# A change to a kernel

A Trainium2 kernel in raw Bass. Each change is traced through the code before it is run; then its result is given, and at the end why.

## The inputs

From the reference program:

~~~python
kernel_name = 'mk_xattn_seq_d2_seqx_r8_557a71'
~~~

The reference program's inputs, by name, type and shape:

~~~text
x: float32 [2, 512, 160]
ctx_2048: float32 [2, 154, 256]
fside_S_0: float32 [512]
L0_xattn_W_q: float32 [160, 160]
L0_xattn_W_k: float32 [256, 160]
L0_xattn_W_v: float32 [256, 160]
L0_xattn_W_k_ip: float32 [256, 160]
L0_xattn_W_v_ip: float32 [256, 160]
L0_xattn_W_out: float32 [160, 160]
L0_xattn_b_out: float32 [160]
L1_xattn_a1_wq: float32 [160, 1280]
L1_xattn_a1_wk: float32 [160, 1280]
L1_xattn_a1_wv: float32 [160, 1280]
L1_xattn_a1_wo: float32 [1280, 160]
L1_xattn_a1_bo: float32 [160]
L1_xattn_a2_wq: float32 [160, 1280]
L1_xattn_a2_wk: float32 [256, 1280]
L1_xattn_a2_wv: float32 [256, 1280]
L1_xattn_a2_wo: float32 [1280, 160]
L1_xattn_a2_bo: float32 [160]
L1_xattn_ff_w1: float32 [160, 1280]
L1_xattn_ff_b1: float32 [1280]
L1_xattn_ff_w2: float32 [640, 160]
L1_xattn_ff_b2: float32 [160]
L1_xattn_ln1_g: float32 [160]
L1_xattn_ln1_b: float32 [160]
L1_xattn_ln2_g: float32 [160]
L1_xattn_ln2_b: float32 [160]
L1_xattn_ln3_g: float32 [160]
L1_xattn_ln3_b: float32 [160]
~~~

## The kernel

This version passes the check below. Parts that the changes do not touch are left out, as marked.

~~~python
import concourse.bass as bass
from concourse import mybir
from contextlib import ExitStack
B, S, C = 2, 512, 160
T, E = 154, 256
NIP = 4
TT = T - NIP
HEADS = 20
P = 128
QT = S // P
NT = B * QT
N = B * S
CT = C - P
KC = S // P
EC = E // P
D0 = C // HEADS
D1 = 64
PAIRS = HEADS // 2
G4 = HEADS // 4
FF = 4 * C
FCH = FF // P
TXTAIL = TT - P
TTAIL = T - P
PW = 160
RHS = TT + D0 + NIP
RHT = TXTAIL + D0 + NIP
# ... lines 27 to 31 left out
SEM_SCALE = 0.5
def cross_attention_block_kernel(nc, A, out):
# ... lines 34 to 36 left out
    AX = mybir.AxisListType
    x, ctx_in = A["x"], A["ctx_2048"]
    with ExitStack() as stack:
        def sb(name, shape, dt=F32):
            return stack.enter_context(nc.sbuf_tensor(name, shape, dt))
        def sem(name):
            return stack.enter_context(nc.semaphore(name))
# ... lines 44 to 48 left out
        ident = sb("ident", [P, P])
        X = sb("X", [P, NT, C])
        nTm, nTt = sb("nTm", [P, N]), sb("nTt", [3 * CT, N])
# ... lines 52 to 56 left out
        smask = sb("smask", [P, QT])
        cm, ct = sb("cm", [P, B, E]), sb("ct", [TTAIL, B, E])
        cT = sb("cT", [P, EC, B, T])
        cT4 = sb("cT4", [P, EC, B, 4, 32])
# ... lines 61 to 68 left out
        def sb0(name, shape, dt=F32):
            return first.enter_context(nc.sbuf_tensor(name, shape, dt))
        wq0, wq0t = sb0("wq0", [P, C]), sb0("wq0t", [CT, C])
        wkv0 = sb0("wkv0", [P, 4, EC, C])
        wo0, wo0t = sb0("wo0", [P, C]), sb0("wo0t", [CT, C])
        wqe, wqet = sb0("wqe", [P, HEADS, 32]), sb0("wqet", [CT, HEADS, 32])
        wke = sb0("wke", [P, 2, EC, HEADS, 32])
        ipn, ips, ipj = sb0("ipn", [B * NIP, E]), sb0("ips", [B * NIP, 4]), sb0("ipj", [B * NIP, E])
# ... lines 77 to 88 stand in the diff
        P0 = sb0("P0", [P, 5, 4, PW])
# ... lines 90 to 96 stand in the diff
        f1 = sb0("f1", [P, NT, HEADS, NIP])
        f2 = sb0("f2", [P, NT, HEADS, NIP])
        FT = sb0("FT", [4 * HEADS, N])
        TX = sb0("TX", [P, NT, HEADS, D0])
        first.close()
        XN = sb("XN", [P, NT, C + 2 * CT])
        nTh, nTl, nT3 = sb("nTh", [P, N], F32R), sb("nTl", [P, N], F32R), sb("nT3", [3 * CT, N], F32R)
# ... lines 104 to 117 left out
        def sba(name, shape, dt=F32R):
# ... lines 119 to 133 left out
        loaded_x, loaded_ctx = sem("loaded_x"), sem("loaded_ctx")
        loaded_w0, loaded_small = sem("loaded_w0"), sem("loaded_small")
        masks_ready = sem("masks_ready")
        spread_ready = sem("spread_ready")
        ip_ready = sem("ip_ready")
        stored = sem("stored")
        ps_ready = sem("ps_ready")
        by_act, by_dve = sem("by_act"), sem("by_dve")
        hi_ready = sem("hi_ready")
        dve_step = sem("dve_step")
        pool_step = sem("pool_step")
        pool_held = sem("pool_held")
        s_ipn = sem("s_ipn")
# ... lines 147 to 158 stand in the diff
        count = {name: sum(e == eng for _, e in USES[:k + 1]) for k, (name, eng) in enumerate(USES)}
        def bank_of(name):
            k = index[name]
            return bank[k % 8] if k < index["n1_m0"] else bank[(k - index["n1_m0"]) % 4]
        def make(pe, name):
            k = index[name]
            if 8 <= k < index["n1_m0"]:
                taken(pe, USES[k - 8][0])
            return bank_of(name)
        def taken(eng, name):
            eng.wait_ge(by_act if USES[index[name]][1] == "act" else by_dve, count[name])
        def made(eng, name):
            eng.wait_ge(ps_ready, index[name] + 1)
            return bank_of(name)
        q0_ready, s0_ready, m0_ready = sem("q0_ready"), sem("s0_ready"), sem("m0_ready")
# ... lines 174 to 179 stand in the diff
                 "kh", "qh", "vh", "misc6", "misc7", "taken6", "taken7")
        at = [{n: sem(f"{n}_{kind}") for n in names} for kind in ("self", "cross")]
        zeroed = sem("zeroed")
        ff_raw, ff_w, ff_g, ff_a, ff_gel, ff_hid = (sem(f"ff_{n}") for n in ("raw", "w", "g", "a", "gel", "hid"))
        ff_out, x_final = sem("ff_out"), sem("x_final")
        def reach(eng, sem_, n):
            if isinstance(n, int) and n <= 0:
# ... lines 187 to 216 left out
        def finish(a, kind, ins):
            ins.then_inc(at[a][f"misc{ {n: bk for n, _, bk in MISC[a]}[kind] }"], 1)
# ... lines 219 to 222 left out
        def take(a, kind, ins):
            ins.then_inc(at[a][f"taken{ {n: bk for n, _, bk in MISC[a]}[kind] }"], 1)
# ... lines 225 to 230 left out
        def _(sp):
            for b in range(B):
                sp.dma_start(cm[:, b, :], ctx_in[b, 0:P, :]).then_inc(loaded_ctx, 16)
                sp.dma_start(ct[:, b, :], ctx_in[b, P:T, :]).then_inc(loaded_ctx, 16)
                sp.dma_start(ipn[b * NIP:(b + 1) * NIP, :], ctx_in[b, TT:T, :]).then_inc(loaded_ctx, 16)
            sp.dma_start(X[:, :, :], x.rearrange("b (t p) c -> p (b t) c", p=P)).then_inc(loaded_x, 16)
            for name, k in W_IN:
                sp.dma_start(wkv0[:, k, :, :], A[name].rearrange("(c p) n -> p c n", p=P)).then_inc(loaded_w0, 16)
            sp.dma_start(wq0[:, :], A["L0_xattn_W_q"][0:P, :]).then_inc(loaded_w0, 16)
            sp.dma_start(wq0t[:, :], A["L0_xattn_W_q"][P:C, :]).then_inc(loaded_w0, 16)
            sp.dma_start(wo0[:, :], A["L0_xattn_W_out"][0:P, :]).then_inc(loaded_w0, 16)
            sp.dma_start(wo0t[:, :], A["L0_xattn_W_out"][P:C, :]).then_inc(loaded_w0, 16)
# ... lines 243 to 256 left out
            def load_pair(i, a):
# ... lines 258 to 262 left out
                for n in ("q", "k", "v"):
                    src = A[f"L1_xattn_{pre}_w{n}"]
                    sp.dma_start(raw[n][:, :], src[0:P, bass.ds(i * P, P)]).then_inc(q["raw"], 16)
                    if src.shape[0] == E:
                        sp.dma_start(rawt[n][:, :], src[P:E, bass.ds(i * P, P)]).then_inc(q["raw"], 16)
# ... lines 268 to 281 left out
            for k in range(3):
                sp.dma_start(f1rawt[k * CT:(k + 1) * CT, :], ff1[P:C, :]).then_inc(ff_raw, 16)
# ... lines 284 to 286 left out
            rows = out.rearrange("b (t p) c -> p (b t) c", p=P)
            for k, t in enumerate(range(0, NT, 3)):
                n = min(3, NT - t)
                sp.wait_ge(x_final, k + 1)
                sp.dma_start(rows[:, t:t + n, :], X[:, t:t + n, :]).then_inc(stored, 16)
            sp.wait_ge(stored, 16 * 3)
        @block.gpsimd
        def _(pool):
            steps = 0
            def hold(sem_, value):
                if isinstance(value, int) and value <= 0:
                    return
                pool.wait_ge(sem_, value)
                pool.sem_inc(pool_held, 1)
            def link(ins):
                nonlocal steps
# ... lines 303 to 333 stand in the diff
                                 .broadcast_to([P, B, HEADS, NIP])).then_inc(ip_ready, 1)
            for c in range(EC):
                for b in range(B):
                    pool.tensor_copy(cT4[:, c, b, :, 0:TTAIL],
                                     cT[:, c, b, P:T].rearrange("p (j n) -> p j n", j=1)
                                     .broadcast_to([P, 4, TTAIL])).then_inc(ip_ready, 1)
            def split_weights(names, q, before):
                for n in names:
                    pool.tensor_copy(wh[n][:, :], raw[n][:, :]).then_inc(q["w"], 1)
                    pool.tensor_copy(w3[n][:, :], rawt[n][0:3 * CT, :]).then_inc(q["w"], 1)
# ... lines 344 to 351 left out
            def weights1(i):
                if inside(i, 0, 1, PAIRS):
                    hold(q["raw"], i * 192 + 192)
                    if not isinstance(i, int) or i > 0:
                        bk, n = shared(0, i - 1, 0, "v")
                        hold(q[f"misc{bk}"], n)
                    split_weights(("q", "k", "v"), q, i * 12)
            weights1(0)
            def queries0(i, n):
                if inside(i, 0, 1, QT):
# ... lines 362 to 367 stand in the diff
                    hold(p0_ready, i * STEPS0 + k + 1)
                    hold(t0_ready, i * STEPS0 + k - 1)
                    pool.tensor_copy(P0t[:, k % 2, :, :], P0[:, k % STEPS0 % 5, :, P:PW]).then_inc(p0t_ready, 1)
            def save0(i, b):
                if inside(i, 0, 1, QT):
                    hold(u0_taken, i * 2 * STEPS0 + 2 * (b + 1) * G4)
# ... lines 374 to 378 left out
            def first_block(i):
                for k in range(STEPS0):
                    tails0(i, k + 2)
                    if k == 0:
                        save0(i - 1, 1)
# ... lines 384 to 390 stand in the diff
            tails0(0, 1)
            sweep(pool, QT, first_block)
            save0(QT - 1, 1)
            pool.wait_ge(loaded_small, 16 * SMALL)
            taken(pool, "x_t1")
            pool.tensor_tensor(X[:, :, :], X[:, :, :], brow[:, 0:1, :].broadcast_to([P, NT, C]), ALU.add)\
# ... lines 397 to 402 left out
            def after_norm(k):
                pool.wait_ge(xn_ready, B * (k + 1))
                pool.tensor_tensor(X[:, :, :], X[:, :, :], brow[:, k + 1:k + 2, :].broadcast_to([P, NT, C]),
                                   ALU.add).then_inc(bias_added, 1)
            def spread(a, i, b):
# ... lines 408 to 414 left out
                pool.tensor_copy(rsp[:, :, :, :], rden[:, b, :, :].rearrange("p t (h o) -> p t h o", o=1)
                                 .broadcast_to([P, QT, 2, D1])).then_inc(q["rsp"], 1)
# ... lines 417 to 423 left out
            def weights2(i):
                if inside(i, 0, 1, PAIRS):
# ... lines 426 to 430 left out
                    for c, src in enumerate((raw, rawt)):
                        pool.tensor_copy(cwk[:, c, :], src["k"][:, :]).then_inc(r["w"], 1)
                    split_weights(("q",), r, i * 6 + 2)
            def value_weights2(i):
                if inside(i, 0, 1, PAIRS):
# ... lines 436 to 439 left out
                    for c, src in enumerate((raw, rawt)):
                        pool.tensor_copy(cwv[:, c, :], src["v"][:, :]).then_inc(r["wv"], 1)
            def tails2(i, k):
                if inside(i, k, 4, 4 * PAIRS):
                    hold(r["p"], i * 8 + 2 * k + 2)
                    hold(r["t"], i * 4 + k - 1)
                    pool.tensor_copy(P2t[:, k % 2, :, :], P2[:, k % 2, :, P:PW]).then_inc(r["pt"], 1)
# ... lines 447 to 485 left out
        def _(act):
            def copy(out_, in_, **kw):
                return act.activation(out_, in_, ACT.Copy, **kw)
            act.wait_ge(square_ready, 1)
            act.activation(ips[:, 3:4], ips[:, 1:2], ACT.Sqrt).then_inc(root_ready, 1)
# ... lines 491 to 504 stand in the diff
                copy(GV[:, b, :, P:TT], ps[:, P:TT].rearrange("p (h t) -> p h t", h=1)
                     .broadcast_to([P, HEADS, TXTAIL]), scale=2.0)
# ... lines 507 to 512 stand in the diff
                v, g = k // G4, k % G4
                reach(act, m0_ready, i * STEPS0 + k + 1)
                reach(act, u0_taken, i * 2 * STEPS0 + 2 * k - 8)
                if g == 0:
                    reach(act, st0_saved, i * 6 + 3 * v - 3)
                for j in range(4):
                    ins = act.activation(P0[:, k % 5, j, 0:TT],
# ... lines 520 to 523 left out
            def evac0(i, k):
# ... lines 525 to 529 left out
                copy(PT0t[:, k % 2, :], bank45[:, 1, 0:P]).then_inc(pt0_ready, 1)
            def first_block(i):
                for k in range(STEPS0):
                    exps0(i, k + 2)
                    evac0(i, k + 1)
            exps0(0, 0)
            exps0(0, 1)
            evac0(0, 0)
# ... lines 538 to 551 stand in the diff
                for b in range(B):
                    act.wait_ge(xn_ready, B * (n - 1) + b + 1)
                    t = slice(b * QT, (b + 1) * QT)
                    copy(XN[:, t, C:C + 2 * CT].rearrange("p t (r c) -> p t r c", r=2),
                         XN[:, t, P:C].rearrange("p t (r c) -> p t r c", r=1).broadcast_to([P, QT, 2, CT]))\
# ... lines 557 to 560 left out
                for b in range(B):
                    cols = slice(b * S, (b + 1) * S)
                    for part, full, high, rows, c in (("m", nTm, nTh, P, o), ("t", nTt, nT3, 3 * CT, o + 2)):
                        ps = made(act, f"n{n}_{part}{b}")
                        for dst in (full, high):
                            ins = act.activation(dst[0:rows, cols], ps[0:rows, :], ACT.Identity,
                                                 scale=gcol[0:rows, c:c + 1], bias=gcol[0:rows, c + 1:c + 2])
                        ins.then_inc(by_act, 1)
            def out_weights(a, i, v):
# ... lines 570 to 573 left out
                copy(wo[:, :], raw["o"][:, :]).then_inc(q["wo"], 1)
# ... lines 575 to 581 left out
            def high1(i, v, kind):
# ... lines 583 to 591 left out
                elif kind == "q":
                    copy(qS[0:64, b, 0, :], ps[0:64, :], scale=D1 ** -0.5)
                    copy(qS[64:P, b, 1, :], ps[64:P, :], scale=D1 ** -0.5).then_inc(q["qh"], 1)
                else:
# ... lines 596 to 599 left out
                    copy(vH[:, b, 1, :, 64:P], ps[:, :, 64:P]).then_inc(q["vh"], 1)
# ... lines 601 to 611 left out
            def high_p(i, k):
                reach(act, q["t"], i * 16 + k + 1)
                reach(act, q["pv"], i * 16 + k - 3)
                copy(pH[:, k % 4, :], bank[2 + k % 2]).then_inc(q["ph"], 1)
# ... lines 616 to 651 left out
            def high2(i, v, kind):
# ... lines 653 to 656 left out
                if kind == "k":
                    copy(k2H[0:64, b, 0, :], ps[0:64, 0:T])
                    copy(k2H[64:P, b, 1, :], ps[64:P, 0:T]).then_inc(r["kh"], 1)
                else:
                    copy(q2H[:, b, :], ps, scale=D1 ** -0.5).then_inc(r["qh"], 1)
# ... lines 662 to 678 left out
            for c in range(FCH):
                for h in range(B):
                    reach(act, ff_g, c * B + h + 1)
                    reach(act, ff_hid, (c - 2) * B + h + 1)
                    act.activation(gel[:, c % 2, h * S:(h + 1) * S], bank[2 + h], ACT.Gelu,
                                   bias=b1col[:, FCH + c:FCH + c + 1]).then_inc(ff_gel, 1)
        @block.vector
        def _(dve):
            steps = 0
            def link(ins):
                nonlocal steps
# ... lines 690 to 695 stand in the diff
            dve.tensor_scalar(ips[:, 1:2], ips[:, 0:1], TINY, None, ALU.max).then_inc(square_ready, 1)
            dve.wait_ge(root_ready, 1)
            link(dve.tensor_scalar(ips[:, 1:2], ips[:, 3:4], EPS_NORM, None, ALU.max))
            link(dve.reciprocal(ips[:, 2:3], ips[:, 1:2]))
            dve.tensor_scalar(ipj[:, :], ipn[:, :], ips[:, 2:3], None, ALU.mult).then_inc(s_ipn, 1)
            dve.wait_ge(masks_ready, 1)
# ... lines 702 to 713 stand in the diff
                g = int(name.split("_")[1])
                if name[0] == "K":
                    link(dve.tensor_scalar(tm0[:, n % 2, 0:B * T], hi0[:, n % 2, 0:B * T].bitcast(F32),
                                           sign_k[:, 0:1], None, ALU.mult))
                    for j in range(4):
                        r = slice(32 * j, 32 * j + 32)
                        ins = dve.scalar_tensor_tensor(
                            out=KB0[r, g, :, j, :], in0=ps[r, 0:B * T].rearrange("p (b t) -> p b t", b=B),
                            scalar=low_k[r, 0:1], in1=tm0[r, n % 2, 0:B * T].rearrange("p (b t) -> p b t", b=B),
# ... lines 723 to 749 stand in the diff
                v, g = k // G4, k % G4
                sc = (bank01, bank23)[k % 2][:, :, 0:2 * T].rearrange("p k (j t) -> p k j t", j=2)
                reach(dve, s0_ready, i * STEPS0 + k + 1)
                if g == 0:
                    reach(dve, st0_saved, i * 6 + 3 * v - 3)
                dve.tensor_reduce(nmax0[:, k % 5, :].rearrange("p (k j) -> p k j", k=2), sc[:, :, :, 0:TT], AX.X,
                                  ALU.max, negate=True)
                dve.tensor_copy(st0[:, v % B, 4 * g:4 * g + 4, 2 + D0 + NIP:ST].rearrange("p (k j) n -> p k j n", k=2),
                                sc[:, :, :, TT:T]).then_inc(m0_ready, 1)
            def norms0(i, k):
                b, g = k // G4, k % G4
                for j in range(4):
# ... lines 762 to 764 left out
                    dve.tensor_tensor_reduce(out=P0[:, k % 5, j, 0:TT], in0=u[:, 0:TT], in1=P0[:, k % 5, j, 0:TT],
                                             scale=1.0, scalar=0.0, op0=ALU.mult, op1=ALU.add,
# ... lines 767 to 775 left out
                    norms0(i, k)
            max0(0, 0)
            max0(0, 1)
            max0(0, 2)
            sweep(dve, QT, first_block)
# ... lines 781 to 811 stand in the diff
                                  made(dve, f"out_{k}")[:, 0:2 * C].rearrange("p (t c) -> p t c", t=2), ALU.add)\
                    .then_inc(by_dve, 1)
            dve.wait_ge(by_dve, sum(e == "dve" for _, e in USES))
            norms = 0
            def norm():
                nonlocal steps, norms
                for t in range(NT):
                    dve.bn_stats(bn6[:, t, :], X[:, t, :]).then_inc(dve_step, 1)
                for t in range(NT):
                    dve.wait_ge(dve_step, steps + t + 1)
                    dve.bn_aggr(mv[:, t, :], bn6[:, t, :]).then_inc(dve_step, 1)
                steps += 2 * NT
                dve.wait_ge(dve_step, steps)
                dve.tensor_scalar(var[:, :], mv[:, :, 1], EPS_LN, None, ALU.add).then_inc(square_ready, 1)
# ... lines 826 to 834 left out
                for b in range(B):
                    cols = slice(b * S, (b + 1) * S)
# ... lines 837 to 850 left out
            def inverse_sums(a, i, v):
# ... lines 852 to 855 left out
                dve.reciprocal(rden[:, v, :, :], den[:, v, :, :]).then_inc(q["rden"], 1)
# ... lines 857 to 893 left out
            def scale_out1(i, v):
# ... lines 895 to 899 left out
                dve.tensor_tensor(oT[:, b, :], bank[4 + b], rbs[:, :], ALU.mult).then_inc(q["o"], 1)
# ... lines 901 to 927 left out
            def max2(i, k):
                if not inside(i, k, 4, 4 * PAIRS):
                    return
                for j in range(2):
                    reach(dve, r["s"], i * 8 + 2 * k + j + 1)
                    dve.tensor_reduce(nmax2[:, k % 2, 2 * j:2 * j + 2],
                                      bank[j][:, 0:2 * T].rearrange("p (h t) -> p h t", h=2),
                                      AX.X, ALU.max, negate=True).then_inc(r["m"], 1)
# ... lines 936 to 942 left out
            def values2(i, v):
# ... lines 944 to 950 left out
                for j in range(2):
                    for h in range(2):
                        rows = slice(64 * j + 32 * h, 64 * j + 32 * h + 32)
# ... lines 954 to 971 left out
            def scale_out2(i, v):
                gone(dve, 1, i, v, "sums")
                reach(dve, r["pv"], i * 4 + 2 * v + 2)
                dve.tensor_tensor(oT[:, v, :], bank[5], rbs[:, :], ALU.mult).then_inc(r["o"], 1)
# ... lines 976 to 1004 left out
            for c in range(FCH):
                for h in range(B):
# ... lines 1007 to 1009 left out
                    cols = slice(h * S, (h + 1) * S)
                    dve.scalar_tensor_tensor(out=hid[:, c % 2, cols], in0=bank[h], scalar=b1col[:, c:c + 1],
                                             in1=gel[:, c % 2, cols], op0=ALU.add, op1=ALU.mult).then_inc(ff_hid, 1)
# ... lines 1013 to 1019 left out
        def _(pe):
            def done(ins):
                ins.then_inc(ps_ready, 1)
            pe.wait_ge(masks_ready, 1)
# ... lines 1024 to 1036 left out
            def turn(src, kind):
                for part, cols in (("m", slice(0, P)), ("t", slice(P, C))):
                    for h in range(B):
                        ps = make(pe, f"{kind}_{part}{h}")
                        for t in range(QT):
                            ins = pe.transpose(ps[0:cols.stop - cols.start, t * P:(t + 1) * P],
                                               src[:, h * QT + t, cols], ident[:, :])
# ... lines 1044 to 1065 stand in the diff
                for b in range(B):
                    ps = make(pe, f"GVt_{b}" if tail else f"GV_{b}")
                    at_ = 0
                    lo = P if tail else 0
                    for width, rhs in ((TT - lo, lambda c: cT[:, c, b, lo:TT]), (C, lambda c: wkv0[:, 2, c, :]),
                                       (NIP, lambda c: ipT[:, c, b * NIP:(b + 1) * NIP])):
                        for c in range(EC):
                            lhs = cT4[:, c, b, :, :] if tail else cT[:, c, b, 0:P]
                            ins = pe.matmul(ps[:, at_:at_ + width], lhs, rhs(c), start=(c == 0), stop=(c == EC - 1))
                        at_ += width
                    done(ins)
            for b in range(B):
                ps = make(pe, f"VB_{b}")
                for c in range(EC):
# ... lines 1080 to 1088 stand in the diff
                v, g = k // G4, k % G4
                reach(pe, q0_ready, i * STEPS0 + k + 1)
                reach(pe, p0_ready, i * STEPS0 + k - 1)
                sc = (bank01, bank23)[k % 2]
                for j in range(2):
                    ins = pe.matmul(sc[:, j, 0:2 * T], qs0[:, v % B, g, :], KB0[:, g, v % B, 2 * j:2 * j + 2, :],
                                    start=True, stop=True)
                ins.then_inc(s0_ready, 1)
            def turn0(i, k):
# ... lines 1098 to 1104 left out
                pe.transpose(bank45[:, 1, 0:P], P0t[:, k % 2, :, :], ident[:, :]).then_inc(t0_ready, 1)
            def mix0(i, n):
                b, g = n // G4, n % G4
                reach(pe, pt0_ready, i * STEPS0 + n + 1)
                for k in range(2):
# ... lines 1110 to 1113 left out
                    ins = pe.matmul(bank67[:, k, 0:2 * RHS].rearrange("p (j t) -> p j t", j=2)[:, :, P:RHS],
                                    PT0t[:, n % 2, :], GVt[:, b, g, 2 * k:2 * k + 2, :], start=False, stop=True,
                                    skip_group_check=True)
# ... lines 1117 to 1119 left out
                    scores0(i, k + 3)
                    turn0(i, k + 1)
                    mix0(i, k)
            scores0(0, 0)
            scores0(0, 1)
# ... lines 1125 to 1156 stand in the diff
                    for part, cols in (("m", slice(0, P)), ("t", slice(P, C + 2 * CT))):
                        ps = make(pe, f"n{n}_{part}{b}")
                        pe.wait_ge(xn_ready if part == "m" else xn3_ready, B * (n - 1) + b + 1)
                        for t in range(QT):
                            ins = pe.transpose(ps[0:cols.stop - cols.start, t * P:(t + 1) * P],
                                               XN[:, b * QT + t, cols], ident[:, :])
                        done(ins)
# ... lines 1164 to 1193 left out
            def inputs1(i, v, kind):
# ... lines 1195 to 1202 left out
                else:
                    for k in range(KC):
                        o, cols = ps[:, k * P:(k + 1) * P], slice(b * S + k * P, b * S + (k + 1) * P)
# ... lines 1206 to 1208 left out
                        ins = pe.matmul(o, nT3[:, cols], w3["v"][:, :], start=False, stop=True,
                                        skip_group_check=True)
# ... lines 1211 to 1298 left out
            def scores2(i, k):
# ... lines 1300 to 1305 left out
                for j in range(2):
                    reach(pe, r["p"], i * 8 + 2 * k + j - 1)
                    o, t = bank[j][:, 0:2 * T], 2 * half + j
                    cols = slice(t * P, (t + 1) * P)
                    pe.matmul(o, q2H[:, b, cols], k2H[:, b, :, :], start=True, stop=False)
                    pe.matmul(o, q2H[:, b, cols], k2L[:, b, :, :], start=False, stop=False)
                    pe.matmul(o, q2L[:, b, cols], k2H[:, b, :, :], start=False, stop=True).then_inc(r["s"], 1)
            def turn2(i, k):
# ... lines 1314 to 1324 left out
                pe.transpose(bank[4][:, 0:P], P2t[:, k % 2, :, :], ident[:, :]).then_inc(r["t"], 1)
            def mix2(i, k):
# ... lines 1327 to 1334 left out
                for j in range(2):
                    o = half * 256 + j * P
                    ins = pe.matmul(bank[5][:, o:o + P], vZ2t[:, b, j, :], P2Tt[:, k % 2, :], start=False, stop=True,
                                    skip_group_check=True)
# ... lines 1339 to 1375 left out
            def ff_back(c):
                for t in range(NT):
                    if t % QT == 0:
                        reach(pe, ff_hid, c * B + t // QT + 1)
                    ins = pe.matmul(bank[4 + t // 3][:, t % 3 * C:(t % 3 + 1) * C], hid[:, c % 2, t * P:(t + 1) * P],
                                    f2w[:, c, :], start=(c == 0 and t % 3 == 0), stop=(c == FCH - 1),
                                    skip_group_check=True)
# ... lines 1383 to 1407 left out
~~~

## The check

Each version is built for the chip and then run in the instruction-level simulator with its race detector on. The run must end, and the outputs must be finite and agree with the reference within bounds. A version can fail by a data race, a semaphore race, a deadlock, NaN or inf, wrong values, a read of memory that it has not written, or a refusal by the build. The simulator fills memory that was never written with NaN and refuses most reads of bytes that still belong to an earlier tile.

## Change 1, to the kernel above

~~~diff
--- before.py
+++ after.py
@@ -77,12 +77,15 @@
         ipR = sb0("ipR", [P, EC, B, HEADS, NIP])
         ipT = sb0("ipT", [P, EC, B * NIP])
         low_q, low_k = sb0("low_q", [P, 1]), sb0("low_k", [P, 1])
+        lows_q = sb0("lows_q", [P, 1])
         sign_q, sign_k = sb0("sign_q", [P, 1]), sb0("sign_k", [P, 1])
         QT0 = sb0("QT0", [P, G4, N], F32R)
         KB0 = sb0("KB0", [P, G4, B, 4, T], F32R)
         hi0, tm0 = sb0("hi0", [P, 2, 512], F32R), sb0("tm0", [P, 2, 512])
         GV, GVt = sb0("GV", [P, B, HEADS, RHS]), sb0("GVt", [P, B, G4, 4, RHT])
         VB0 = sb0("VB0", [4 * HEADS, B, C])
+        VT0, VT0t = sb0("VT0", [P, B, 4 * HEADS]), sb0("VT0t", [CT, B, 4 * HEADS])
+        VW0 = sb0("VW0", [4 * HEADS, B, C])
         bmask = sb0("bmask", [4 * HEADS, C])
         qs0 = sb0("qs0", [P, B, G4, P], F32R)
         nmax0 = sb0("nmax0", [P, 5, 4])
@@ -90,7 +93,6 @@
         P0t = sb0("P0t", [P, 2, 4, 32])
         PT0, PT0t = sb0("PT0", [P, 2, 4, P]), sb0("PT0t", [P, 2, P])
         den0 = sb0("den0", [P, B, HEADS])
-        scl = sb0("scl", [P, 512])
         st0 = sb0("st0", [P, B, HEADS, ST])
         sta = sb0("sta", [P, NT, HEADS, ST])
         h1, h2, h3 = sb0("h1", [P, NT, HEADS]), sb0("h2", [P, NT, HEADS]), sb0("h3", [P, NT, HEADS])
@@ -147,12 +149,14 @@
         square_ready, root_ready = sem("square_ready"), sem("root_ready")
         USES = [("cT0", "act"), ("cT1", "act"), ("ipT", "dve"),
                 ("x_m0", "act"), ("x_m1", "act"), ("x_t0", "dve"), ("x_t1", "dve")]
-        USES += [(f"K0_{g}", "dve") for g in range(G4)]
-        USES += [(f"Q0_{g}_{h}", "dve") for g in range(G4) for h in range(B)]
         USES += [("GV_0", "act"), ("GV_1", "act"), ("GVt_0", "dve"), ("GVt_1", "dve"),
                  ("VB_0", "dve"), ("VB_1", "dve")]
-        USES += [("F_0", "act"), ("F_1", "act"), ("O_m0", "act"), ("O_m1", "act"), ("O_t0", "act"),
-                 ("O_t1", "act")] + [(f"out_{k}", "dve") for k in range(4)]
+        USES += [(f"K0_{g}", "dve") for g in range(G4)]
+        USES += [("VT_0", "act"), ("VT_1", "act"), ("VW_0", "act"), ("VW_1", "act")]
+        USES += [(f"Q0_{b}_{g}", "dve") for b in range(B) for g in range(G4)]
+        for b in range(B):
+            USES += [(f"TX_m{b}", "act"), (f"TX_t{b}", "act")]
+        USES += [("F_0", "act"), ("F_1", "act")] + [(f"out_{k}", "dve") for k in range(4)]
         for k in (1, 2, 3):
             USES += [(f"n{k}_{p}", "act") for p in ("m0", "t0", "m1", "t1")]
         index = {name: k for k, (name, _) in enumerate(USES)}
@@ -174,6 +178,7 @@
         p0_ready, p0t_ready, t0_ready, pt0_ready = sem("p0_ready"), sem("p0t_ready"), sem("t0_ready"), sem("pt0_ready")
         u0_ready, u0_taken, st0_saved = sem("u0_ready"), sem("u0_taken"), sem("st0_saved")
         f_ready, fe_ready, fn_ready = sem("f_ready"), sem("fe_ready"), sem("fn_ready")
+        tx_ready = sem("tx_ready")
         xn_ready, xn3_ready, bias_added = sem("xn_ready"), sem("xn3_ready"), sem("bias_added")
         nl_ready = sem("nl_ready")
         names = ("raw", "rawo", "w", "wv", "wo", "s", "m", "p", "pt", "t", "ph", "pd", "pv", "rden", "rsp", "o",
@@ -303,31 +308,22 @@
                 steps += 1
                 ins.then_inc(pool_step, 1)
                 pool.wait_ge(pool_step, steps)
-            pool.memset(ident[:, :], 0.0).then_inc(pool_step, 1)
+            link(pool.memset(ident[:, :], 0.0))
+            pool.affine_select(out=ident[:, :], in_=ident[:, :], compare_op=ALU.not_equal, fill=1.0,
+                               base=0, pattern=[[-1, P]], channel_multiplier=1).then_inc(masks_ready, 1)
+            pool.memset(wke[:, :, :, :, :], 0.0)
+            pool.memset(wqe[:, :, :], 0.0)
+            pool.memset(wqet[:, :, :], 0.0).then_inc(masks_ready, 1)
+            pool.memset(cT4[:, :, :, :, :], 0.0).then_inc(pool_step, 1)
             pool.memset(bmask[:, :], 1.0).then_inc(pool_step, 1)
-            pool.memset(KB0[:, :, :, :, :].bitcast(F32), 0.0).then_inc(pool_step, 1)
-            pool.memset(GVt[:, :, :, :, :], 0.0).then_inc(pool_step, 1)
-            pool.memset(P0[:, :, :, TT:PW], 0.0).then_inc(pool_step, 1)
-            pool.memset(cT4[:, :, :, :, :], 0.0).then_inc(pool_step, 1)
-            pool.memset(wqe[:, :, :], 0.0).then_inc(pool_step, 1)
-            pool.memset(wqet[:, :, :], 0.0).then_inc(pool_step, 1)
-            pool.memset(wke[:, :, :, :, :], 0.0).then_inc(pool_step, 1)
-            steps += 9
+            steps += 2
             pool.wait_ge(pool_step, steps)
-            link(pool.affine_select(out=ident[:, :], in_=ident[:, :], compare_op=ALU.not_equal, fill=1.0,
-                                    base=0, pattern=[[-1, P]], channel_multiplier=1))
             bm = bmask[:, :].rearrange("p (h d) -> p h d", d=D0)
             link(pool.affine_select(out=bm, in_=bm, compare_op=ALU.is_ge, fill=0.0, base=0,
                                     pattern=[[-NIP, HEADS], [0, D0]], channel_multiplier=1))
             pool.affine_select(out=bm, in_=bm, compare_op=ALU.is_ge, fill=0.0, base=NIP - 1,
                                pattern=[[NIP, HEADS], [0, D0]], channel_multiplier=-1).then_inc(masks_ready, 1)
-            pool.wait_ge(loaded_w0, 16 * 8)
-            for dst, src in [(wqe[:, :, 0:24], wq0[:, :]), (wqet[:, :, 0:24], wq0t[:, :])] + [
-                    (wke[:, k, c, :, 0:24], wkv0[:, k, c, :]) for k in range(2) for c in range(EC)]:
-                rows = src.shape[0]
-                pool.tensor_copy(dst.rearrange("p h (r d) -> p h r d", r=3),
-                                 src.rearrange("p (h r d) -> p h r d", r=1, d=D0)
-                                 .broadcast_to([rows, HEADS, 3, D0])).then_inc(spread_ready, 1)
+            pool.memset(P0[:, :, :, TT:PW], 0.0).then_inc(masks_ready, 1)
             taken(pool, "cT1")
             for c in range(EC):
                 pool.tensor_copy(ipR[:, c, :, :, :], cT[:, c, :, TT:T].rearrange("p b (h n) -> p b h n", h=1)
@@ -362,6 +358,8 @@
                     if not isinstance(i, int) or i > 0:
                         hold(s0_ready, (i - 1) * STEPS0 + n + 1)
                     b, g = n // G4, n % G4
+                    if isinstance(i, int) and i == 0:
+                        taken(pool, f"Q0_{b}_{g}")
                     pool.tensor_copy(qs0[:, b, g, :], QT0[:, g, bass.ds(i * P + b * S, P)]).then_inc(q0_ready, 1)
             def tails0(i, k):
                 if inside(i, k, STEPS0, QT * STEPS0):
@@ -384,7 +382,6 @@
                     if k == 5:
                         save0(i, 0)
                     queries0(i + 1, k)
-            taken(pool, f"Q0_{G4 - 1}_{B - 1}")
             for n in range(STEPS0):
                 queries0(0, n)
             tails0(0, 0)
@@ -491,14 +488,16 @@
             for c in range(EC):
                 copy(cT[:, c, :, :], made(act, f"cT{c}")[:, 0:B * T].rearrange("p (b t) -> p b t", b=B))\
                     .then_inc(by_act, 1)
+            act.wait_ge(masks_ready, 2)
+            act.wait_ge(loaded_w0, 16 * 8)
             for h in range(B):
                 copy(nTm[:, h * S:(h + 1) * S], made(act, f"x_m{h}")).then_inc(by_act, 1)
-            for n, (name, _) in enumerate([u for u in USES if u[0][:3] in ("K0_", "Q0_")]):
-                if n >= 2:
-                    taken(act, [u[0] for u in USES if u[0][:3] in ("K0_", "Q0_")][n - 2])
-                cols = B * T if name[0] == "K" else 512
-                copy(hi0[:, n % 2, 0:cols], made(act, name)[:, 0:cols],
-                     scale=1.0 if name[0] == "K" else D0 ** -0.5).then_inc(hi_ready, 1)
+            for dst, src in [(wke[:, k, c, :, 0:24], wkv0[:, k, c, :]) for k in range(2) for c in range(EC)] + [
+                    (wqe[:, :, 0:24], wq0[:, :]), (wqet[:, :, 0:24], wq0t[:, :])]:
+                rows = src.shape[0]
+                copy(dst.rearrange("p h (r d) -> p h r d", r=3),
+                     src.rearrange("p (h r d) -> p h r d", r=1, d=D0)
+                     .broadcast_to([rows, HEADS, 3, D0])).then_inc(spread_ready, 1)
             for b in range(B):
                 ps = made(act, f"GV_{b}")
                 copy(GV[:, b, :, 0:P], ps[:, 0:P].rearrange("p (h t) -> p h t", h=1).broadcast_to([P, HEADS, P]))
@@ -507,6 +506,20 @@
                 copy(GV[:, b, :, TT:TT + D0], ps[:, TT:TT + C].rearrange("p (h d) -> p h d", d=D0))
                 copy(GV[:, b, :, TT + D0:RHS], ps[:, TT + C:TT + C + NIP].rearrange("p (h n) -> p h n", h=1)
                      .broadcast_to([P, HEADS, NIP])).then_inc(by_act, 1)
+            halves = [u[0] for u in USES if u[0][:3] in ("K0_", "Q0_")]
+            for n, name in enumerate(halves):
+                if n == G4:
+                    for b in range(B):
+                        ps = made(act, f"VT_{b}")
+                        copy(VT0[:, b, :], ps[:, 0:4 * HEADS])
+                        copy(VT0t[:, b, :], ps[0:CT, 4 * HEADS:8 * HEADS]).then_inc(by_act, 1)
+                    for b in range(B):
+                        copy(VW0[:, b, :], made(act, f"VW_{b}")[0:4 * HEADS, 0:C]).then_inc(by_act, 1)
+                if n >= 2:
+                    taken(act, halves[n - 2])
+                cols = B * T if name[0] == "K" else 512
+                copy(hi0[:, n % 2, 0:cols], made(act, name)[:, 0:cols],
+                     scale=1.0 if name[0] == "K" else D0 ** -0.5).then_inc(hi_ready, 1)
             def exps0(i, k):
                 if not inside(i, k, STEPS0, QT * STEPS0):
                     return
@@ -538,14 +551,14 @@
             sweep(act, QT, first_block)
             act.wait_ge(square_ready, 2)
             act.activation(h1[:, :, :], h3[:, :, :], ACT.Sqrt).then_inc(root_ready, 1)
-            act.wait_ge(f_ready, 1)
-            act.activation(f2[:, :, :, :], f1[:, :, :, :], ACT.Exp).then_inc(fe_ready, 1)
-            for h in range(B):
-                copy(FT[:, h * S:(h + 1) * S], made(act, f"F_{h}")[0:4 * HEADS, :]).then_inc(by_act, 1)
-            for h in range(B):
-                copy(nTm[:, h * S:(h + 1) * S], made(act, f"O_m{h}")).then_inc(by_act, 1)
-            for h in range(B):
-                copy(nTt[0:CT, h * S:(h + 1) * S], made(act, f"O_t{h}")[0:CT, :]).then_inc(by_act, 1)
+            for b in range(B):
+                cols, t = slice(b * S, (b + 1) * S), slice(b * QT, (b + 1) * QT)
+                copy(nTm[:, cols], made(act, f"TX_m{b}")).then_inc(by_act, 1)
+                copy(nTt[0:CT, cols], made(act, f"TX_t{b}")[0:CT, :]).then_inc(by_act, 1)
+                act.wait_ge(f_ready, b + 1)
+                act.activation(f2[:, t, :, :], f1[:, t, :, :], ACT.Exp).then_inc(fe_ready, 1)
+            for b in range(B):
+                copy(FT[:, b * S:(b + 1) * S], made(act, f"F_{b}")[0:4 * HEADS, :]).then_inc(by_act, 1)
             def norm_out(n):
                 act.wait_ge(square_ready, n + 2)
                 act.activation(root[:, :], var[:, :], ACT.Sqrt).then_inc(root_ready, 1)
@@ -690,6 +703,10 @@
                 steps += 1
                 ins.then_inc(dve_step, 1)
                 dve.wait_ge(dve_step, steps)
+            dve.memset(KB0[:, :, :, :, :].bitcast(F32), 0.0).then_inc(dve_step, 1)
+            dve.memset(GVt[:, :, :, :, :], 0.0).then_inc(dve_step, 1)
+            steps += 2
+            dve.wait_ge(dve_step, steps)
             dve.wait_ge(loaded_ctx, 96)
             link(dve.tensor_tensor_reduce(out=ipj[:, :], in0=ipn[:, :], in1=ipn[:, :], scale=1.0, scalar=0.0,
                                           op0=ALU.mult, op1=ALU.add, accum_out=ips[:, 0:1]))
@@ -702,12 +719,30 @@
             heads = ident[:, :].rearrange("p (j r) -> p j r", j=4)
             link(dve.tensor_reduce(low_q[:, :], heads[:, :, 16:24], AX.XY, ALU.add))
             link(dve.tensor_reduce(low_k[:, :], heads[:, :, 8:16], AX.XY, ALU.add))
+            dve.tensor_scalar(lows_q[:, :], low_q[:, :], D0 ** -0.5, None, ALU.mult).then_inc(dve_step, 1)
+            steps += 1
             link(dve.tensor_scalar(sign_q[:, :], low_q[:, :], -2.0, 1.0, ALU.mult, ALU.add))
             link(dve.tensor_scalar(sign_k[:, :], low_k[:, :], -2.0, 1.0, ALU.mult, ALU.add))
             dve.tensor_copy(ipT[:, :, :], made(dve, "ipT")[:, 0:EC * B * NIP].rearrange("p (c n) -> p c n", c=EC))\
                 .then_inc(by_dve, 1)
             for h in range(B):
                 dve.tensor_copy(nTt[0:CT, h * S:(h + 1) * S], made(dve, f"x_t{h}")[0:CT, :]).then_inc(by_dve, 1)
+            for b in range(B):
+                ps = made(dve, f"GVt_{b}")
+                for j in range(4):
+                    r = slice(32 * j, 32 * j + 32)
+                    dve.tensor_copy(GVt[r, b, :, j, 0:TXTAIL], ps[r, 0:TXTAIL].rearrange("p (g t) -> p g t", g=1)
+                                    .broadcast_to([32, G4, TXTAIL]))
+                    dve.tensor_copy(GVt[r, b, :, j, TXTAIL:TXTAIL + D0],
+                                    ps[r, TXTAIL:TXTAIL + C].rearrange("p (g j d) -> p g j d", j=4, d=D0)[:, :, j, :])
+                    ins = dve.tensor_copy(GVt[r, b, :, j, TXTAIL + D0:RHT],
+                                          ps[r, TXTAIL + C:TXTAIL + C + NIP].rearrange("p (g n) -> p g n", g=1)
+                                          .broadcast_to([32, G4, NIP]))
+                ins.then_inc(by_dve, 1)
+            dve.wait_ge(masks_ready, 4)
+            for b in range(B):
+                dve.tensor_tensor(VB0[:, b, :], made(dve, f"VB_{b}")[0:4 * HEADS, 0:C], bmask[:, :], ALU.mult)\
+                    .then_inc(by_dve, 1)
             for n, (name, _) in enumerate([u for u in USES if u[0][:3] in ("K0_", "Q0_")]):
                 ps = made(dve, name)
                 dve.wait_ge(hi_ready, n + 1)
@@ -723,27 +758,11 @@
                             op0=ALU.mult, op1=ALU.add)
                     ins.then_inc(by_dve, 1)
                 else:
-                    h = int(name.split("_")[2])
+                    h, g = (int(v) for v in name.split("_")[1:])
                     link(dve.tensor_scalar(tm0[:, n % 2, :], hi0[:, n % 2, :].bitcast(F32), sign_q[:, 0:1], None,
                                            ALU.mult))
-                    link(dve.tensor_scalar(scl[:, :], ps, D0 ** -0.5, low_q[:, 0:1], ALU.mult, ALU.mult))
-                    dve.tensor_tensor(QT0[:, g, h * S:(h + 1) * S], scl[:, :], tm0[:, n % 2, :], ALU.add)\
-                        .then_inc(by_dve, 1)
-            for b in range(B):
-                ps = made(dve, f"GVt_{b}")
-                for j in range(4):
-                    r = slice(32 * j, 32 * j + 32)
-                    dve.tensor_copy(GVt[r, b, :, j, 0:TXTAIL], ps[r, 0:TXTAIL].rearrange("p (g t) -> p g t", g=1)
-                                    .broadcast_to([32, G4, TXTAIL]))
-                    dve.tensor_copy(GVt[r, b, :, j, TXTAIL:TXTAIL + D0],
-                                    ps[r, TXTAIL:TXTAIL + C].rearrange("p (g j d) -> p g j d", j=4, d=D0)[:, :, j, :])
-                    ins = dve.tensor_copy(GVt[r, b, :, j, TXTAIL + D0:RHT],
-                                          ps[r, TXTAIL + C:TXTAIL + C + NIP].rearrange("p (g n) -> p g n", g=1)
-                                          .broadcast_to([32, G4, NIP]))
-                ins.then_inc(by_dve, 1)
-            for b in range(B):
-                dve.tensor_tensor(VB0[:, b, :], made(dve, f"VB_{b}")[0:4 * HEADS, 0:C], bmask[:, :], ALU.mult)\
-                    .then_inc(by_dve, 1)
+                    dve.scalar_tensor_tensor(out=QT0[:, g, h * S:(h + 1) * S], in0=ps, scalar=lows_q[:, 0:1],
+                                             in1=tm0[:, n % 2, :], op0=ALU.mult, op1=ALU.add).then_inc(by_dve, 1)
             def max0(i, k):
                 if not inside(i, k, STEPS0, QT * STEPS0):
                     return
@@ -781,31 +800,32 @@
             reach(dve, st0_saved, 6 * QT)
             sq, sums = sta[:, :, :, 0], sta[:, :, :, 1]
             text, dots, simg = sta[:, :, :, 2:2 + D0], sta[:, :, :, 2 + D0:2 + D0 + NIP], sta[:, :, :, 2 + D0 + NIP:ST]
-            def wide(t, n):
-                return t[:, :, :].rearrange("p t (h o) -> p t h o", o=1).broadcast_to([P, NT, HEADS, n])
             dve.tensor_scalar(h3[:, :, :], sq, TINY, None, ALU.max).then_inc(square_ready, 1)
+            link(dve.reciprocal(h2[:, :, :], sums))
+            batches = [slice(b * QT, (b + 1) * QT) for b in range(B)]
+            def wide(t, k, n):
+                return t[:, k, :].rearrange("p t (h o) -> p t h o", o=1).broadcast_to([P, QT, HEADS, n])
+            for k in batches:
+                dve.tensor_tensor(TX[:, k, :, :], text[:, k], wide(h2, k, D0), ALU.mult).then_inc(tx_ready, 1)
             dve.wait_ge(root_ready, 2)
+            dve.wait_ge(tx_ready, B)
             link(dve.scalar_tensor_tensor(out=h2[:, :, :], in0=sums, scalar=EPS_NORM, in1=h1[:, :, :],
                                           op0=ALU.mult, op1=ALU.max))
             link(dve.reciprocal(h1[:, :, :], h2[:, :, :]))
-            link(dve.tensor_tensor(f1[:, :, :, :], dots, wide(h1, NIP), ALU.mult))
-            link(dve.scalar_tensor_tensor(out=f2[:, :, :, :], in0=f1[:, :, :, :], scalar=SEM_SCALE, in1=simg,
-                                          op0=ALU.mult, op1=ALU.add))
-            link(dve.tensor_reduce(h2[:, :, :], f2[:, :, :, :], AX.X, ALU.max))
-            dve.tensor_tensor(f1[:, :, :, :], f2[:, :, :, :], wide(h2, NIP), ALU.subtract).then_inc(f_ready, 1)
-            link(dve.reciprocal(h3[:, :, :], sums))
-            dve.tensor_tensor(TX[:, :, :, :], text, wide(h3, D0), ALU.mult).then_inc(dve_step, 1)
-            steps += 1
-            dve.wait_ge(fe_ready, 1)
-            link(dve.tensor_reduce(h1[:, :, :], f2[:, :, :, :], AX.X, ALU.add))
-            link(dve.reciprocal(h2[:, :, :], h1[:, :, :]))
+            for k in batches:
+                link(dve.tensor_tensor(f1[:, k, :, :], dots[:, k], wide(h1, k, NIP), ALU.mult))
+                link(dve.scalar_tensor_tensor(out=f2[:, k, :, :], in0=f1[:, k, :, :], scalar=SEM_SCALE,
+                                              in1=simg[:, k], op0=ALU.mult, op1=ALU.add))
+                link(dve.tensor_reduce(h2[:, k, :], f2[:, k, :, :], AX.X, ALU.max))
+                dve.tensor_tensor(f1[:, k, :, :], f2[:, k, :, :], wide(h2, k, NIP), ALU.subtract).then_inc(f_ready, 1)
             dve.wait_ge(loaded_small, 16 * SMALL)
-            for b in range(B):
-                ins = dve.tensor_tensor(h3[:, b * QT:(b + 1) * QT, :], h2[:, b * QT:(b + 1) * QT, :],
-                                        smask[:, :].rearrange("p (t o) -> p t o", o=1).broadcast_to([P, QT, HEADS]),
-                                        ALU.mult)
-            link(ins)
-            dve.tensor_tensor(f1[:, :, :, :], f2[:, :, :, :], wide(h3, NIP), ALU.mult).then_inc(fn_ready, 1)
+            for b, k in enumerate(batches):
+                dve.wait_ge(fe_ready, b + 1)
+                link(dve.tensor_reduce(h1[:, k, :], f2[:, k, :, :], AX.X, ALU.add))
+                link(dve.reciprocal(h2[:, k, :], h1[:, k, :]))
+                link(dve.tensor_tensor(h3[:, k, :], h2[:, k, :], smask[:, :].rearrange("p (t o) -> p t o", o=1)
+                                       .broadcast_to([P, QT, HEADS]), ALU.mult))
+                dve.tensor_tensor(f1[:, k, :, :], f2[:, k, :, :], wide(h3, k, NIP), ALU.mult).then_inc(fn_ready, 1)
             dve.wait_ge(bias_added, 1)
             for k in range(4):
                 dve.tensor_tensor(X[:, 2 * k:2 * k + 2, :], X[:, 2 * k:2 * k + 2, :],
@@ -1044,22 +1064,7 @@
                         done(ins)
             pe.wait_ge(loaded_x, 16)
             turn(X, "x")
-            pe.wait_ge(spread_ready, 6)
-            taken(pe, "cT1")
-            for g in range(G4):
-                ps = make(pe, f"K0_{g}")[:, 0:B * T].rearrange("p (b t) -> p b t", b=B)
-                for k, cols in ((0, slice(0, TT)), (1, slice(TT, T))):
-                    for c in range(EC):
-                        ins = pe.matmul(ps[:, :, cols], wke[:, k, c, 4 * g:4 * g + 4, :], cT[:, c, :, cols],
-                                        start=(c == 0), stop=(c == EC - 1))
-                done(ins)
-            taken(pe, "x_m1")
-            taken(pe, "x_t1")
-            for g in range(G4):
-                for h in range(B):
-                    ps = make(pe, f"Q0_{g}_{h}")
-                    pe.matmul(ps, wqe[:, 4 * g:4 * g + 4, :], nTm[:, h * S:(h + 1) * S], start=True, stop=False)
-                    done(pe.matmul(ps, wqet[:, 4 * g:4 * g + 4, :], nTt[0:CT, h * S:(h + 1) * S], start=False, stop=True))
+            pe.wait_ge(loaded_w0, 16 * 8)
             pe.wait_ge(ip_ready, EC + EC * B)
             taken(pe, "ipT")
             for tail in range(2):
@@ -1080,9 +1085,35 @@
                     ins = pe.matmul(ps[0:4 * HEADS, 0:C], ipR[:, c, b, :, :], wkv0[:, 3, c, :],
                                     start=(c == 0), stop=(c == EC - 1))
                 done(ins)
-            taken(pe, "GVt_1")
-            taken(pe, "VB_1")
-            taken(pe, "GV_1")
+            pe.wait_ge(spread_ready, 6)
+            taken(pe, "cT1")
+            for g in range(G4):
+                ps = make(pe, f"K0_{g}")[:, 0:B * T].rearrange("p (b t) -> p b t", b=B)
+                for k, cols in ((0, slice(0, TT)), (1, slice(TT, T))):
+                    for c in range(EC):
+                        ins = pe.matmul(ps[:, :, cols], wke[:, k, c, 4 * g:4 * g + 4, :], cT[:, c, :, cols],
+                                        start=(c == 0), stop=(c == EC - 1))
+                done(ins)
+            for b in range(B):
+                ps = make(pe, f"VT_{b}")
+                taken(pe, f"VB_{b}")
+                pe.transpose(ps[:, 0:4 * HEADS], VB0[:, b, 0:P], ident[0:4 * HEADS, 0:4 * HEADS])
+                done(pe.transpose(ps[0:CT, 4 * HEADS:8 * HEADS], VB0[:, b, P:C], ident[0:4 * HEADS, 0:4 * HEADS]))
+            for b in range(B):
+                ps = make(pe, f"VW_{b}")
+                taken(pe, f"VT_{b}")
+                pe.matmul(ps[0:4 * HEADS, 0:C], VT0[:, b, :], wo0[:, :], start=True, stop=False)
+                done(pe.matmul(ps[0:4 * HEADS, 0:C], VT0t[:, b, :], wo0t[:, :], start=False, stop=True))
+            taken(pe, "x_m1")
+            taken(pe, "x_t1")
+            for b in range(B):
+                cols = slice(b * S, (b + 1) * S)
+                for g in range(G4):
+                    ps = make(pe, f"Q0_{b}_{g}")
+                    pe.matmul(ps, wqe[:, 4 * g:4 * g + 4, :], nTm[:, cols], start=True, stop=False)
+                    done(pe.matmul(ps, wqet[:, 4 * g:4 * g + 4, :], nTt[0:CT, cols], start=False, stop=True))
+            taken(pe, f"Q0_{B - 1}_{G4 - 1}")
+            taken(pe, "VW_1")
             def scores0(i, k):
                 if not inside(i, k, STEPS0, QT * STEPS0):
                     return
@@ -1125,32 +1156,31 @@
             scores0(0, 2)
             turn0(0, 0)
             sweep(pe, QT, first_block)
-            pe.wait_ge(fn_ready, 1)
-            for h in range(B):
-                ps = make(pe, f"F_{h}")
+            for b in range(B):
+                pe.wait_ge(tx_ready, b + 1)
+                for part, lo, hi in (("m", 0, P), ("t", P, C)):
+                    ps = make(pe, f"TX_{part}{b}")
+                    for t in range(QT):
+                        tx = TX[:, b * QT + t, :, :].rearrange("p h d -> p (h d)")
+                        ins = pe.transpose(ps[0:hi - lo, t * P:(t + 1) * P], tx[:, lo:hi], ident[:, :])
+                    done(ins)
+            for b in range(B):
+                pe.wait_ge(fn_ready, b + 1)
+                ps = make(pe, f"F_{b}")
                 for t in range(QT):
                     ins = pe.transpose(ps[0:4 * HEADS, t * P:(t + 1) * P],
-                                       f1[:, h * QT + t, :, :].rearrange("p h n -> p (h n)"), ident[:, :])
+                                       f1[:, b * QT + t, :, :].rearrange("p h n -> p (h n)"), ident[:, :])
                 done(ins)
-            for part, lo, hi in (("m", 0, P), ("t", P, C)):
-                for b in range(B):
-                    ps = make(pe, f"O_{part}{b}")[0:hi - lo, :]
-                    taken(pe, f"F_{b}")
-                    pe.matmul(ps, VB0[:, b, lo:hi], FT[:, b * S:(b + 1) * S], start=True, stop=False,
-                              skip_group_check=True)
-                    for t in range(QT):
-                        tx = TX[:, b * QT + t, :, :].rearrange("p h d -> p (h d)")
-                        ins = pe.matmul(ps[:, t * P:(t + 1) * P], tx[:, lo:hi], ident[:, :], start=False,
-                                        stop=True, skip_group_check=True)
-                    done(ins)
             for k in range(4):
+                b = k // 2
                 ps = make(pe, f"out_{k}")
-                taken(pe, "O_t1")
+                taken(pe, f"F_{b}")
                 for j in range(2):
-                    t = 2 * k + j
-                    pe.matmul(ps[:, j * C:(j + 1) * C], nTm[:, t * P:(t + 1) * P], wo0[:, :], start=True, stop=False)
-                    ins = pe.matmul(ps[:, j * C:(j + 1) * C], nTt[0:CT, t * P:(t + 1) * P], wo0t[:, :], start=False,
-                                    stop=True)
+                    t = slice((2 * k + j) * P, (2 * k + j + 1) * P)
+                    o = ps[:, j * C:(j + 1) * C]
+                    pe.matmul(o, nTm[:, t], wo0[:, :], start=True, stop=False)
+                    pe.matmul(o, nTt[0:CT, t], wo0t[:, :], start=False, stop=False)
+                    ins = pe.matmul(o, FT[:, t], VW0[:, b, :], start=False, stop=True)
                 done(ins)
             def turn_norm(n):
                 for b in range(B):
~~~

### Trace

1. Hunks in order.
- Tiles: adds `lows_q`, `VT0`, `VT0t`, `VW0`; removes `scl`.
- `USES`: new order with VT, VW and TX names. The O names go, and Q0 is named by batch then group.
- Semaphore: `tx_ready` added.
- Pool: memsets reordered, `masks_ready` now reaches 4, the spread is removed, and a wait is added per Q0 use.
- ACT: does the spread, then GV, then K0/Q0 with VT/VW between. The tail does TX, Exp, FT.
- DVE: zeroes `KB0` and `GVt`, makes `lows_q`, runs GVt/VB before K0/Q0, and splits the tail by batch.
- PE: order GV, VB, K0, VT, VW, Q0. The tail is TX, F, then a three-matmul out.

2. `USES` numbers.
- cT0, cT1, ipT are 0-2; x_m0, x_m1, x_t0, x_t1 are 3-6; GV 7-8; GVt 9-10; VB 11-12; K0 13-17.
- VT 18-19; VW 20-21; Q0 22-31; TX_m0, t0, m1, t1 are 32-35; F 36-37; out 38-41; n1_m0 is 42.
- PE issues exactly that order, so `ps_ready` at index+1 names the right use.
- DVE's takes run ipT, x_t0, x_t1, GVt, VB, K0, Q0, out. ACT's run cT, x_m, GV, VT, VW, TX_m0, TX_t0, TX_m1, TX_t1, F. Both match their subsequences, so every `count` is right.

3. Do early bank waits form a cycle?
- K0_2 (15) waits for GV_0, K0_4 (17) for GVt_0, VT_0 (18) for GVt_1, VW_1 (21) for K0_0, and Q0_0_0 (22) for K0_1.
- ACT reads K0_0 to K0_4, then at n=5 handles VT and VW before Q0_0_0. At n=2 it waits for K0_0 to be taken; DVE needs only `hi_ready` 1 for that.
- PE's VT needs VB, which DVE completes before K0. PE's VW needs VT from ACT, whose preceding halves need K0_0 to K0_2 taken.
- Nothing waits forward. Q0_0_0 needs K0_1, and ACT reaches it after VW_1.

4. Pool startup.
- The ident memset is linked (`pool_step` 1). The affine gives `masks_ready` 1, and the wqet memset gives 2. The cT4 and bmask memsets bring `pool_step` to 3, and `steps += 2` agrees.
- The two bmask selects are separated by `link`, and the last gives `masks_ready` 3. The P0 memset gives 4.
- Is wke zeroed when ACT sees 2? The wke and wqe memsets carry no increment. The Trainium skill's GPSIMD page says each core starts N+1 after its own share of N, and an instruction completes once all eight are done. Completion of the wqet memset therefore implies the two earlier ones.
- PE and DVE wait for 1 and need only ident. All increments come from one engine in order, so a later one cannot stand in for an earlier one.

5. P0's tail zeroes are no longer followed by a Pool wait on `pool_step` before `tails0` reads columns 128-159. DVE runs `dve.wait_ge(masks_ready, 4)` before VB and long before `max0`; ACT's exps wait for `m0_ready`; Pool holds on `p0_ready`. The incrementing line for `p0_ready` is left out, but ACT's P0 write already lies behind DVE's wait.

6. Spread on ACT.
- It waits for `masks_ready` 2 and `loaded_w0` 128. The eight DMAs are four wkv0, wq0, wq0t, wo0 and wo0t.
- It gives 4+2 = 6 increments, and PE waits for 6 before K0.
- Patterns have three free dims, 20 x 3 x 8, a form ACT also uses for XN. The removed Pool wait on `loaded_w0` is replaced by ACT's and PE's own. GV and VB read wkv0 after PE's wait.

7. DVE startup.
- The two memsets reach `dve_step` 2 and are waited. `KB0` and `GVt` are written later only by DVE.
- `lows_q` reads the linked `low_q`. `steps += 1` followed by the next `link` waits for both increments.
- The old Q value was ps·0.3536·low_q + tm0; the new one is ps·lows_q + tm0, the same. One input is PSUM and one SBUF, with the scalar in SBUF, which is legal.
- `tm0` slot n%2 is rewritten two uses later, after the link of use n-1, so the earlier reader is complete.
- `hi0` slots stay guarded by `taken(act, halves[n - 2])`.

8. Q0 naming and Pool. "Q0_1_3" splits to h=1, g=3; PE writes wqe group 3 against batch 1 columns. Pool's n=8 gives b=1, g=3 and waits for that same name. It reads `QT0[:, 3, 512:640]`. Iterations with i above 0 follow all ten waits.

9. VT and VW.
- `VB0[:, b, 0:128]` is 80x128, transposed with an 80x80 identity to 128x80. The tail is 80x32 to 32x80 at columns 80-159, matching ACT's `4 * HEADS:8 * HEADS`.
- VW is 128x80 against wo0 128x160, plus 32x80 against wo0t, giving 80x160.
- Each read has a taken wait: VB_b, VT_b, and before the sweep VW_1. ACT's unincremented first copy is followed in FIFO order by the counted one.
- Before scores, Q0_1_4 covers earlier DVE takes, and VW_1 covers GV and VT on ACT.

10. Tail banks. TX uses 0-3, F 4-5, out_0 and out_1 use 6-7, and out_2 and out_3 use 0-1. Are sweep readers gone? DVE waits for `st0_saved` 6·QT, then gives `tx_ready`, and PE waits for it. Score banks were read by DVE and by ACT's exps, whose P0 fed that work. out_2 waits for TX_m0. n1_m0 reuses bank 0, but its `xn_ready` follows DVE's wait for all `by_dve` takes.

11. DVE tail hazards.
- h2 = 1/sums is linked; both TX products read it, and `wait_ge(tx_ready, B)` precedes its overwrite.
- ACT reads h3 and writes h1 before `root_ready` 2. h1 is overwritten after a linked read.
- Batch 0 touches slices 0-3, batch 1 slices 4-7. f2[k] is read by subtract, whose completion is `f_ready` b+1, before ACT's Exp overwrites it.
- f1[k] is rewritten after `fe_ready` b+1, so ACT's read is complete. h3 is linked before its read.

12. Tail cycle? PE makes all four TX uses needing only `tx_ready`. ACT takes TX_m0 and TX_t0, then waits for `f_ready` 1, which needs DVE only. DVE waits for `fe_ready` 1 after both `f_ready` increments. PE then waits for `fn_ready`. All advance.

13. Out. (TX + FᵀVB)Wo equals TX·Wo + Fᵀ(VB·Wo). For k=0 and 1, tiles 0-3 use batch 0; for k=2 and 3, tiles 4-7 use batch 1, as `b = k // 2` gives. `taken(F_b)` on ACT follows every TX take. In the bank the second group's start clears bits only after the first group has finished. The order of the sums differs only by rounding.

14. Space. VT0 640, VT0t 640, VW0 1280 and lows_q 4 bytes against scl's 2048 is small growth; the total cannot be formed. Lines 243-256, which may guard DMA loads into reused memory, are left out. FT and VW0 are last read by the same out matmuls that already read wo0.

15. Weighing. No printed fault was found. The riskiest new access is ACT's write over wke after memsets without increments, closed by `act.wait_ge(masks_ready, 2)` with per-core order. Next is the h2 overwrite, closed by `dve.wait_ge(tx_ready, B)`. The forecast is a pass, with some doubt left for unseen overlays.

Verdict before the run: it passes the check (chance of passing: 82 in 100).

### Result

The version passed the check.

## Why change 1 passed

A near version failed with a data race:

~~~text
RaceCondition: Single-core race (core 0)
READ(wkv0) without proper synchronization with prior op WRITE(wkv0) that updates loaded_w0 to 48, but this READ only waited on loaded_w0 >= 0. The prior op is SDMA packets on HWDGE queue of SP (qSPDynamicHW) engines 0,1,2,3,4,5,6,7,8,9,10,11,12,13,14,15 (#9 on engine 0).
Prior Instruction I-61 :  SP DMACopy out=[dt.float32@wkv0_set+640:[[1280, 128], [160, 2], [1, 160]]] in=[dt.float32@in_L0_xattn_W_v_set:[[160, 128], [20480, 2], [1, 160]]] queue=qSPDynamicHW mode=Copy oob_is_err=True cce_op=AluOpType.bypass single_packet=False ant_dge_precooked=True  update:S[loaded_w0]+=16
[cut]
~~~

From that version to this one:

~~~diff
--- before.py
+++ after.py
@@ -1065,4 +1065,5 @@
             pe.wait_ge(loaded_x, 16)
             turn(X, "x")
+            pe.wait_ge(loaded_w0, 16 * 8)
             pe.wait_ge(ip_ready, EC + EC * B)
             taken(pe, "ipT")
~~~

The change moves PE's GV, GVt and VB matmuls ahead of the K0 block. They read `wkv0[:, 2, c, :]` and `wkv0[:, 3, c, :]` straight from the DMA destination. In the old order they came after `pe.wait_ge(spread_ready, 6)`. Pool posted those six copies only after its own `pool.wait_ge(loaded_w0, 16 * 8)`, so PE inherited the load's completion. Now `spread_ready` is awaited after VB, so it no longer covers GV. ACT has its own wait, but PE does not inherit it before GV or GVt: the first PE wait on an ACT step behind it is the bank wait of VB_0, for `x_m0` to be taken.

The line that closes the gap is `pe.wait_ge(loaded_w0, 16 * 8)` after `turn(X, "x")`. It asks for all eight weight DMAs. The near version differs only by lacking it. Its message reports a read of `wkv0` that waited on `loaded_w0 >= 0`, against I-61, the third load, from `L0_xattn_W_v` at `wkv0_set+640`. Since each k holds 2 × 160 = 320 elements, offset 640 is k = 2. The reader is not named; it is likely the GV_0 matmul with rhs `wkv0[:, 2, c, :]`.

The deciding rule is in the Trainium skill's DMA page: data has landed only when the full completion count has arrived. The message shows the checker enforcing it.

The trace in hindsight. The forecast was right. Step 6 decided it, though in two short sentences: "The removed Pool wait on `loaded_w0` is replaced by ACT's and PE's own. GV and VB read wkv0 after PE's wait." Recounted: 4 + 4 DMAs give 128, and 4 + 2 copies give 6. Step 15 ranked the `wke` memsets and the `h2` overwrite as riskiest; the near run shows the `wkv0` read breaks when its line is absent. Steps 5 and 14 touched left-out lines, the `p0_ready` increment and lines 243-256. The pass settles both doubts for the simulator only; neither was run on a chip.

To carry over. When matmuls move ahead of a wait on a derived semaphore, such as `spread_ready`, list the DMA-loaded buffers they read directly. Check that the reading engine still waits for the full load count, itself or by inheriting another engine's wait, before the first such read.
